# A change to a kernel

A Trainium2 kernel in raw Bass. Each change is traced through the code before it is run; then its result is given, and at the end why.

## The inputs

The reference program's inputs, by name, type and shape:

~~~text
L0_attn_hidden_states: float32 [8, 512, 512]
L0_attn_w_q: float32 [512, 512]
L0_attn_w_kv: float32 [64, 512]
L0_attn_w_proj: float32 [512, 512]
L0_attn_b_proj: float32 [512]
L0_ffn_gate_w: float32 [32, 512]
L0_ffn_gate_bias: float32 [32]
L0_ffn_fc1_w: float32 [256, 512]
L0_ffn_fc2_w: float32 [512, 256]
L0_ffn_w1: float32 [32, 256, 256]
L0_ffn_w2: float32 [32, 256, 256]
L0_ffn_shared_up_w: float32 [1024, 512]
L0_ffn_shared_down_w: float32 [512, 1024]
~~~

## The kernel

This version passes the check below. Parts that the changes do not touch are left out, as marked.

~~~python
import numpy as np
import concourse.bass as bass
from concourse import mybir
from contextlib import ExitStack
F32 = mybir.dt.float32
F32R = mybir.dt.float32r
U32 = mybir.dt.uint32
I32 = mybir.dt.int32
ALU = mybir.AluOpType
ACT = mybir.ActivationFunctionType
AX = mybir.AxisListType
P = 128
B, S, D = 8, 512, 512
T = B * S
TB = S // P
G = T // P
KC = D // P
NH, HD = 16, 32
LAT, INTER, E = 256, 256, 32
NG, GE = 4, 8
# ... lines 21 to 25 left out
FG = LAT + E
# ... lines 27 to 33 left out
WIDTHS = dict(ident=P, tri=P, mask=S, cosq=S, sinq=S, cosk=S, sink=S, token=G, earlier=NG * NG, tile=9, lane=1, spare=1)
# ... lines 35 to 43 left out
def at(i, per, n):
    return i * per + (BASE + n)
def three(pe, out, lhs, rhs, first, last):
    (lh, ll), (rh, rl) = lhs, rhs
    pe.matmul(out, ll, rh, start=first, stop=False)
    pe.matmul(out, lh, rl, start=False, stop=False)
    return pe.matmul(out, lh, rh, start=False, stop=last)
# ... lines 51 to 68 left out
def front(nc, x, consts, fc1g, xnt_hi, xnt_lo, xh, xlo, rows, cst, logits, spare, weights):
    with ExitStack() as ctx:
        def sb(name, shape, dt=F32):
            return ctx.enter_context(nc.sbuf_tensor(name, shape, dt))
        def sem(name):
            return ctx.enter_context(nc.semaphore(name))
        R = 2
        ident = cst[:, COL["ident"]]
        wst = spare[:, 0:KC * FG].rearrange("p (c n) -> p c n", c=KC)
        whi = sb("f_whi", [P, KC, FG], F32R)
        wlo = sb("f_wlo", [P, KC, FG], F32R)
        xt = [sb(f"f_xt{u}", [P, TB, D]) for u in range(R)]
        hi, lo = [sb("f_hi", [P, KC, S], F32R), xh], [sb("f_lo", [P, KC, S], F32R), xlo]
# ... lines 82 to 89 left out
        pt = [ctx.enter_context(nc.psum_tensor(f"f_pt{c}", [P, S], F32)) for c in range(KC)]
        pf = [ctx.enter_context(nc.psum_tensor(f"f_pf{i}", [P, S], F32)) for i in range(TB)]
# ... lines 92 to 114 left out
        def first(i):
# ... lines 116 to 119 left out
        def _(sp):
            for s_ in xnt_saved:
                sp.sem_inc(s_, 16 * BASE)
            def load(i, u):
                if not first(i):
# ... lines 125 to 132 left out
            def store_halves(i, u):
# ... lines 134 to 136 left out
                for half_of, to in ((hi, xnt_hi), (lo, xnt_lo)):
                    sp.dma_start(to[bass.ds(group(i, u), 1)].rearrange("a p c s -> (a p) c s"),
# ... lines 139 to 144 left out
        def _(act):
# ... lines 146 to 150 left out
            act.dma_start(ident, consts[:, COL["ident"]]).then_inc(ident_in, 16)
            act.dma_start(cst[:, P:NCONST], consts[:, P:NCONST]).then_inc(cst_in, 16)
            act.wait_ge(w_in, 16)
            nc.scalar.activation(whi[:, :, :], wst[:, :, :], ACT.Copy).then_inc(whi_made, 1)
# ... lines 155 to 157 left out
            def high(i, u):
                act.wait_ge(xnt_done, after(i, u, TB, TB))
                if not first(i):
                    act.wait_ge(xnt_saved[u % R], stored(i, u - R))
                act.wait_ge(fc_done, after(i, u - R, TB, TB))
                for c in range(KC):
                    nc.scalar.activation(hi[u % R][:, c, :], pt[c][:, :], ACT.Copy).then_inc(hi_made, 1)
            def latent(i, u):
                if not first(i):
                    act.wait_ge(xl_saved[u % R], xl_stored(i, u - R))
                act.wait_ge(lg_made, after(i, u - R, TB, TB))
                for t in range(TB):
                    act.wait_ge(fc_done, after(i, u, TB, t + 1))
                    nc.scalar.activation(xl[u % R][:, t, :], pf[t][:, 0:FG], ACT.Copy).then_inc(xl_made, 1)
# ... lines 172 to 174 left out
            def high_pieces(i, u):
                for k in range(*PIECES_OF[i * R + u]):
                    act.wait_ge(piece_in[k % UNDER_WAY], 16 * (k // UNDER_WAY + 1))
                    nc.scalar.activation(part(2, PIECES[k]), part(1, PIECES[k]), ACT.Copy).then_inc(piece_hi_made, 1)
# ... lines 179 to 186 left out
        def _(pe):
# ... lines 188 to 190 left out
            def turn(i, u):
                pe.wait_ge(lo_made, after(i, u, KC, 0))
                for t in range(TB):
                    pe.wait_ge(xn_made, after(i, u, TB, t + 1))
                    for c in range(KC):
                        mm = pe.transpose(pt[c][:, t * P:(t + 1) * P], xn[:, t, c * P:(c + 1) * P], ident)
                    mm.then_inc(xnt_done, 1)
            def multiply(i, u):
                if first(i) and u == 0:
                    pe.wait_ge(wlo_made, 1)
                pe.wait_ge(lo_made, after(i, u, KC, KC))
                for t in range(TB):
                    pe.wait_ge(xl_made, after(i, u - 1, TB, t + 1))
                    for c in range(KC):
                        tok = slice(t * P, (t + 1) * P)
                        mm = three(pe, pf[t][:, 0:FG], (hi[u % R][:, c, tok], lo[u % R][:, c, tok]),
                                   (whi[:, c, :], wlo[:, c, :]), c == 0, c == KC - 1)
                    mm.then_inc(fc_done, 1)
            in_a_row(((1, turn), (2, multiply)), B, R)
        @block.vector
        def _(dve):
# ... lines 212 to 241 left out
            def low(i, u):
                dve.wait_ge(fc_done, after(i, u - R, TB, TB))
                if not first(i):
                    dve.wait_ge(xnt_saved[u % R], stored(i, u - R))
                for c in range(KC):
                    dve.wait_ge(hi_made, after(i, u, KC, c + 1))
                    nc.vector.tensor_tensor(lo[u % R][:, c, :], pt[c][:, :], hi[u % R][:, c, :].bitcast(F32),
# ... lines 249 to 255 left out
            nc.vector.tensor_tensor(wlo[:, :, :], wst[:, :, :], whi[:, :, :].bitcast(F32), ALU.subtract).then_inc(wlo_made, 1)
# ... lines 257 to 266 left out
COUNT_SLOT, RANK_SLOTS = 8, (10, 11)
class Routing:
    def __init__(self, nc, sb, sem, bias, logits, rows, slots_sb, pads_sb, empty, xs, experts_dram, shifts_dram, cst,
# ... lines 270 to 273 left out
        self.bank = one_bank
# ... lines 275 to 311 left out
    def save_tables(self, sp):
        sp.wait_ge(self.expert_made, 1)
        for at_, of in ((EXPERT_AT, self.expert_i), (DUE_AT, self.due_i)):
            sp.dma_start(self.experts_dram[at_:at_ + 3 * P].rearrange("(p q) -> p q", p=P), of).then_inc(self.expert_saved, 16)
# ... lines 316 to 325 left out
    def exponentials(self, act):
# ... lines 327 to 329 left out
        nc.scalar.activation(self.ones_r[:, :], self.ones, ACT.Copy).then_inc(self.rounded, 1)
        nc.scalar.activation(self.tri_r[:, :], self.cst[:, COL["tri"]], ACT.Copy).then_inc(self.rounded, 1)
    def blocks(self, a):
        return a.rearrange("p (b r) e -> p b r e", r=SHIFT_BLOCK)
    def count_tokens(self, pe):
# ... lines 335 to 337 left out
        out = self.bank[:, 0:NBLOCK * E].rearrange("p (b e) -> p b e", e=E)
# ... lines 339 to 341 left out
    def rank(self, pe, h):
# ... lines 343 to 345 left out
        out = self.bank.rearrange("p (b r e) -> p b r e", r=SHIFT_BLOCK, e=E)
# ... lines 347 to 362 left out
    def add_groups(self, dve):
# ... lines 364 to 367 left out
        first, second = biased.rearrange("p g (n e) -> p (g n) e", e=GE), None
        large, small = self.large, self.small
        while n:
            to = [a[:, 0:G * NG * n].rearrange("p (m e) -> p m e", e=n) for a in (large, small)]
            lower, upper = first[:, :, 0:n], first[:, :, n:2 * n]
            if second is None:
                nc.vector.tensor_tensor(to[0], lower, upper, ALU.max)
                link(nc.vector.tensor_tensor(to[1], lower, upper, ALU.min))
            else:
                between = other[:, :, :].rearrange(flat)[:, 0:G * NG * n].rearrange("p (m e) -> p m e", e=n)
                nc.vector.tensor_tensor(to[0], lower, upper, ALU.max)
                nc.vector.tensor_tensor(between, lower, upper, ALU.min)
                link(nc.vector.tensor_tensor(to[1], second[:, :, 0:n], second[:, :, n:2 * n], ALU.max))
                link(nc.vector.tensor_tensor(to[1], between, to[1], ALU.max))
            first, second = to
# ... lines 383 to 386 left out
        link(nc.vector.tensor_tensor(self.first_g, first.rearrange("p m e -> p (m e)"), second.rearrange("p m e -> p (m e)"), ALU.add))
# ... lines 388 to 392 left out
        earlier = (self.cst[:, COL["earlier"]].rearrange("p (a b) -> p a b", a=NG).unsqueeze(1)
                   .broadcast_to([P, G, NG, NG]))
# ... lines 395 to 404 left out
    def find_largest(self, dve):
        for g in range(G):
            last = self.nc.vector.max(self.top8[:, g, :], self.biased[:, g, :])
        self.link(dve, last)
    def mark_largest(self, dve, h):
        for g in range(h * G // 2, (h + 1) * G // 2):
            last = self.nc.vector.match_replace(out=self.other[:, g, :], in_to_replace=self.top8[:, g, :],
                                                in_values=self.biased[:, g, :], imm_value=BIG)
        self.link(dve, last)
# ... lines 414 to 437 left out
    def lay_out(self, dve):
        nc, link = self.nc, lambda ins: self.link(dve, ins)
        for z in self.tiles:
            last = nc.vector.memset(z[:, 0:16], 0.0)
        dve.wait_ge(self.counted, 1)
        link(nc.vector.tensor_copy(self.count, self.bank[:, (NBLOCK - 1) * E:NBLOCK * E]))
# ... lines 444 to 453 left out
    def place(self, dve, h):
# ... lines 455 to 459 left out
        link(nc.vector.tensor_tensor(self.value, self.bank.rearrange("p (g e) -> p g e", e=E),
# ... lines 461 to 463 left out
        for g in range(G // 2):
            last = nc.vector.max(self.top8[:, h * G // 2 + g, :], self.value[:, g, :])
        link(last)
# ... lines 467 to 483 left out
                                     cst[:, COL["tile"]].unsqueeze(2).broadcast_to([P, 9, E]), ALU.is_le))
        link(nc.vector.tensor_reduce(expert_f, self.owner, AX.X, ALU.add))
        link(nc.vector.tensor_scalar(expert_f, expert_f, float(E - 1), None, ALU.min))
        link(nc.vector.tensor_copy(self.expert_i, expert_f[:, 0:3]))
        for n in range(2):
            link(nc.vector.tensor_tensor(due_f[:, 3 * n:3 * n + 3], expert_f[:, 0:3], expert_f[:, 3 * n + 3:3 * n + 6], ALU.subtract))
            link(nc.vector.tensor_scalar(due_f[:, 3 * n:3 * n + 3], due_f[:, 3 * n:3 * n + 3], 2.0, float(E << n), ALU.is_ge, ALU.mult))
        link(nc.vector.tensor_tensor(due_f[:, 0:3], due_f[:, 0:3], due_f[:, 3:6], ALU.add))
        link(nc.vector.tensor_tensor(self.due_i, due_f[:, 0:3], expert_f[:, 0:3], ALU.add))
        link(nc.vector.tensor_scalar(self.shift_i, self.expert_i, 1, HALF_SUMS.bit_length() - 1,
                                     ALU.bitwise_and, ALU.logical_shift_left))
        link(nc.vector.tensor_copy(self.shift_f, self.shift_i))
        nc.vector.tensor_copy(self.end_i, self.end).then_inc(self.expert_made, 1)
NSLOT = NH + 2
PACE = (B - 1) * NH * TB // (G // 2)
HC = NH // KC
SHALF = S // 2
ROWS = [3, 2, 1, 0]
QR = HC + 1
SPC = [0, 128, 384, 768]
NSP = 10 * P
PROJ_AT = 13
PTC = {0: (0, 0), 1: (512, 128), 3: (896, 384), 2: (1024, 256)}
def q_slot(n):
    return (n - 1) * HC
Q_AT = {q_slot(n): n for n in range(1, KC)}
U_ORDER = []
for _s in range(NH):
    U_ORDER.append(f"up{_s}")
# ... lines 513 to 518 stand in the diff
U_AT = {n: k for k, n in enumerate(U_ORDER)}
def middle(nc, sems, x, bproj, xnt_hi, xnt_lo, xh, xlo, rows, wq, wkv, wproj, wup, wdown, cst, slots_sb, pads_sb, empty, xs, sums, partial,
           logits, biased, picked, ot_flat, bias, experts_dram, shifts_dram, wproj_dram):
    with ExitStack() as ctx:
        def sb(name, shape, dt=F32):
            return ctx.enter_context(nc.sbuf_tensor(name, shape, dt))
        def sem(name):
            return sems.enter_context(nc.semaphore(name))
        def pb(name):
            return ctx.enter_context(nc.psum_tensor(name, [P, S], F32))
        ident = cst[:, COL["ident"]]
        mask = cst[:, COL["mask"]]
        tables = {"q": (cst[:, COL["cosq"]], cst[:, COL["sinq"]]), "k": (cst[:, COL["cosk"]], cst[:, COL["sink"]])}
        (wkv_hi, wkv_lo), (down_hi, down_lo) = [[w.rearrange("p (c n) -> p c n", c=c) for w in pair]
                                                for pair, c in ((wkv, KC), (wdown, SC))]
        (wq_hi, wq_lo), (up_hi, up_lo) = [[w.rearrange("p (n c m) -> p n c m", c=KC, m=P) for w in pair] for pair in (wq, wup)]
        proj_raw, proj_hi, proj_lo = wproj
        kv = sb("m_kv", [P, S])
        with ExitStack() as over:
            q = over.enter_context(nc.sbuf_tensor("m_q", [P, S], F32))
        qlo = sb("m_qlo", [P, S], F32R)
        rot = sb("m_rot", [P, S])
        qhi = sb("m_qhi", [P, S], F32R)
        qs = sb("m_qs", [96, QR, S], F32R)
        ks = sb("m_ks", [96, S], F32R)
        vals = sb("m_vals", [P, TB, HD])
        sc = sb("m_sc", [P, 2, NSP])
        low = sb("m_low", [P, 2, TB])
        total = sb("m_total", [P, 2, TB])
        inv = sb("m_inv", [P, 2, TB])
        ot = ot_flat[:, :].rearrange("p (c s) -> p c s", c=KC)
        with ExitStack() as over:
            pt = over.enter_context(nc.sbuf_tensor("m_pt", [P, HC, NSP], F32))
        sb("m_first", [P, HC * NSP - 2 * KC * S])
        oh, ol = (sb(f"m_o{n}", [P, KC, S], F32R) for n in ("h", "l"))
        relu = sb("m_relu", [P, SHALF])
        sq = sb("m_sq", [P, SHALF])
        sq_parts = sb("m_sq_parts", [P, 2, 2, SHALF], F32R)
        sqhi, sqlo = sq_parts[:, 0, :, :], sq_parts[:, 1, :, :]
        res = sb("m_res", [P, TB, D])
        bp = sb("m_bp", [P, D])
        row = [sb(f"m_row{u}", [P, ROW]) for u in range(2)]
        psS = [pb(f"m_psS{i}") for i in range(2)]
# ... lines 562 to 567 stand in the diff
        qk_copied, hi_made = sem("m_qk_copied"), sem("m_hi_made")
        exp_done, relu_made, sqhi_made = sem("m_exp_done"), sem("m_relu_made"), sem("m_sqhi_made")
        ta_out, tb_out, o_out = sem("m_ta_out"), sem("m_tb_out"), sem("m_o_out")
        rot_step, rotated, lo_made, v_made = sem("m_rot_step"), sem("m_rotated"), sem("m_lo_made"), sem("m_v_made")
        s_out, inv_made, scaled = sem("m_s_out"), sem("m_inv_made"), sem("m_scaled")
        sq_made, sqlo_made, res_made, y_out = sem("m_sq_made"), sem("m_sqlo_made"), sem("m_res_made"), sem("m_y_out")
        xh_in, xlo_in, bp_in, res_in = sem("m_xh_in"), sem("m_xlo_in"), sem("m_bp_in"), sem("m_res_in")
        qs_in = [[sem(f"m_qs_in{u}_{j}") for j in range(HC)] for u in range(2)]
        saved = sem("m_saved")
        row_in = [sem(f"m_row_in{u}") for u in range(2)]
        sent = [sem(f"m_sent{u}") for u in range(2)]
        zeroed = sem("m_zeroed")
        pads_sent = sem("m_pads_sent")
        proj_in, proj_hi_made, proj_lo_made = sem("m_proj_in"), sem("m_proj_hi_made"), sem("m_proj_lo_made")
        oh_made, ol_made = sem("m_oh_made"), sem("m_ol_made")
        routing = Routing(nc, sb, sem, bias, logits, rows, slots_sb, pads_sb, empty, xs, experts_dram, shifts_dram, cst,
                          ot_flat[:, :], biased, picked[:, 0, :, :], picked[:, 1, :, :], [r[:, :] for r in row], psO[:, :])
        all_sent, tables_saved = sem("m_all_sent"), sem("m_tables_saved")
        NQ = 3 * 16
        def stacked(b, c):
            return b * (2 * NQ) + (16 * BASE + NQ * (c // 2 + c % 2))
        def queries_before(b, name):
            c = int(name[1:])
            return before(b if c else b + 1, c)
        def before(b, c):
            return (b, c - 1) if c else (b - 1, KC - 1)
        def sp_program(sp):
            def load_tokens(b, h):
                tok = slice(h * SHALF, (h + 1) * SHALF)
                for to, src, landed in ((xh, xnt_hi, xh_in), (xlo, xnt_lo, xlo_in)):
                    sp.dma_start(to[:, :, tok].bitcast(F32),
                                 src[bass.ds(b, 1)].rearrange("a p c s -> (a p) c s")[:, :, tok]).then_inc(landed, 16)
            def stack(b, c, turn):
                sp.wait_ge(hi_made, at(turn, NQK, QK_AT[f"q{c}"] + 1))
                sp.sem_inc(sp_passed, 1)
                def move(j, k, src):
                    sp.dma_start(qs[k * HD:(k + 1) * HD, (b * NH + c * HC + j) % QR, :].bitcast(F32),
                                 src[j * HD:(j + 1) * HD, :].bitcast(F32)).then_inc(qs_in[c % 2][j], 16)
                for j in range(HC):
                    if b * NH + c * HC + j >= QR:
                        sp.wait_ge(s_done, at(b, NH * TB, TB * (c * HC + j + 1 - QR)))
                    move(j, 0, qhi)
                    move(j, 1, qhi)
                    if j == 0:
                        sp.wait_ge(lo_made, at(turn, NQK, QK_AT[f"q{c}"] + 1))
                    move(j, 2, qlo)
            for j in range(HC):
# ... lines 615 to 619 left out
            def turn(b, last):
# ... lines 621 to 628 left out
                if not last:
                    sp.wait_ge(u_done, at(b, NU, U_AT["q3"] + 1))
# ... lines 631 to 634 left out
                if not last:
                    sp.wait_ge(u_done, at(b, NU, U_AT["up15"] + 1))
# ... lines 637 to 672 left out
                                       empty[:, 0:LAT].unsqueeze(1).broadcast_to([P, 2, LAT])).then_inc(zeroed, 16)
                pool.wait_ge(row_in[g % 2], 16 * (g // 2 + 1))
                pool.sem_inc(pool_passed, 1)
                for k in range(TOPK):
                    scatter(g, k)
                    if k == TOPK // 2 - 1 and g + 1 < G:
                        if g >= 1:
                            pool.wait_ge(sent[(g + 1) % 2], 16 * TOPK * ((g + 1) // 2))
                        load(g + 1)
                fill(g)
            for u in range(2):
                pool.wait_ge(sent[u], 16 * TOPK * G // 2)
            pool.wait_ge(pads_sent, 16 * G)
            pool.wait_ge(zeroed, 16 * len(sums) * (1 + G // 2))
            pool.sem_inc(all_sent, 1)
        def act_program(act, load_first_rows):
            for s_ in (exp_done, relu_made, sqhi_made, ta_out, tb_out, o_out):
                act.sem_inc(s_, BASE)
            act.sem_inc(qk_copied, BASE - 2)
            act.sem_inc(hi_made, BASE - 2)
            act.sem_inc(saved, 16 * BASE)
            def copy_out(b, name):
                act.wait_ge(u_done, at(b, NU, U_AT[name] + 1))
                if name == "kv":
                    act.wait_ge(v_made, at(b, 1, 0))
                    act.wait_ge(lo_made, at(b, NQK, QK_AT["kv"] + 1 - NQK))
                else:
                    bb, cc = queries_before(b, name)
# ... lines 701 to 707 stand in the diff
                    act.wait_ge(s_done, at(b, NH * TB, NH * TB))
                    nc.scalar.activation(ks[:, :], kv[0:96, :], ACT.Copy).then_inc(hi_made, 1)
                else:
                    c = int(name[1:])
                    bb, cc = before(b if c else b + 1, c)
                    for j in range(HC):
                        act.wait_ge(qs_in[cc % 2][j], stacked(bb, cc))
                    nc.scalar.activation(qhi[:, :], q[:, :], ACT.Copy).then_inc(hi_made, 1)
            routing.exponentials(act)
            for name in ("q0", "kv"):
                copy_out(-1, name)
            for name in ("q0", "kv"):
                high(-1, name)
            def batch(b, first):
                def exps(h, i):
                    k = h * TB + ROWS.index(i)
                    act.wait_ge(s_out, at(b, NH * TB, k + 1))
                    if i == ROWS[0]:
                        act.wait_ge(inv_made, at(b, NH, h - 1))
                    cols = sc[:, h % 2, SPC[i]:SPC[i] + (i + 1) * P]
                    nc.scalar.activation(cols, cols, ACT.Exp, bias=low[:, h % 2, i:i + 1], scale=-1.0,
                                         accum_out=total[:, h % 2, i:i + 1]).then_inc(exp_done, 1)
                def tb(h):
                    act.wait_ge(t_done, at(b, 3 * NH, 3 * h + 2))
                    nc.scalar.activation(pt[:, h % HC, 512:1024], psT[1][:, :], ACT.Copy).then_inc(tb_out, 1)
                def ta(h, c):
                    act.wait_ge(t_done, at(b, 3 * NH, 3 * h + (1 if c == 0 else 3)))
                    if c == 0:
# ... lines 736 to 742 stand in the diff
                    if first and c == 1:
                        act.wait_ge(routing.tagged_saved, 16)
                    if c == KC - 1:
                        for k in range(c):
                            nc.scalar.activation(oh[:, k, :], ot[:, k, :], ACT.Copy).then_inc(oh_made, 1)
                        act.sem_inc(o_out, 1)
                        nc.scalar.activation(oh[:, c, :], psO[:, :], ACT.Copy).then_inc(oh_made, 1)
                        return
                    nc.scalar.activation(ot[:, c, :], psO[:, :], ACT.Copy).then_inc(o_out, 1)
                def shared(s):
                    act.wait_ge(u_done, at(b, NU, U_AT[f"up{s}"] + 1))
                    act.wait_ge(sq_made, at(b, NH, s))
                    act.wait_ge(sqhi_made, at(b, NH, s))
                    nc.scalar.activation(relu[:, :], psU[:, 0:SHALF], ACT.Relu).then_inc(relu_made, 1)
                    act.wait_ge(relu_made, at(b, NH, s + 1))
                    act.wait_ge(y_step, at(b, NH, s - 1))
                    nc.scalar.activation(sqhi[:, s % 2, :], relu[:, :], ACT.Square).then_inc(sqhi_made, 1)
                for s in range(NSLOT):
                    t = s - 1
                    if s < NH:
                        for i in ROWS:
                            exps(s, i)
                    if s == 2 and not first:
                        store(b - 1, 1, at(b, 8, 0))
                    if 0 <= t < NH:
                        ta(t, 0)
                    if s < NH:
                        shared(s)
                    if s > HC and s % HC == 1:
                        keep(s // HC - 1)
                    if first and PROJ_AT <= s < PROJ_AT + KC:
                        act.wait_ge(proj_in, 16)
                        c = s - PROJ_AT
                        nc.scalar.activation(proj_hi[:, c, :], proj_raw[:, c, :], ACT.Copy).then_inc(proj_hi_made, 1)
                    if s - 2 in Q_AT:
# ... lines 778 to 786 stand in the diff
                    high(b, "q0")
                    high(b, "kv")
                else:
                    act.wait_ge(all_sent, 1)
                    load_first_rows(act)
                store(b, 0, at(b, 8, 6))
            def store(b, half, added):
                act.wait_ge(y_out, added)
                act.dma_start(partial[bass.ds(b * S + half * SHALF, SHALF), :].rearrange("(i p) d -> p i d", p=P),
                              res[:, 2 * half:2 * half + 2, :]).then_inc(saved, 16)
            for b in range(B):
                batch(b, b == 0)
            store(B - 1, 1, at(B, 8, 0))
        def dve_program(dve):
            dve.sem_inc(rot_step, BASE - 2 * 3)
            dve.sem_inc(rotated, BASE - 2)
            dve.sem_inc(lo_made, BASE - 2)
            dve.sem_inc(v_made, BASE - 1)
            for s_ in (s_out, inv_made, scaled, sq_made, sqlo_made, res_made, y_out):
                dve.sem_inc(s_, BASE)
            def rotate(b, name, parts=(0, 1)):
                n = QK_AT[name]
                x_ = kv[0:96, :] if name == "kv" else q[:, :]
                r_ = rot[0:96, :] if name == "kv" else rot[:, :]
                cos, sin = (a[0:96, :] if name == "kv" else a for a in tables["k" if name == "kv" else "q"])
                if 0 in parts:
                    dve.wait_ge(qk_copied, at(b, NQK, n + 1))
                    dve.wait_ge(rotated, at(b, NQK, n))
                    dve.sem_inc(dve_passed, 1)
                    nc.vector.stream_shuffle(r_, x_, [(i + HD // 2) % HD for i in range(HD)]).then_inc(rot_step, 1)
                    dve.wait_ge(rot_step, at(b, 3 * NQK, 3 * n + 1))
                    nc.vector.tensor_tensor(x_, x_, cos, ALU.mult).then_inc(rot_step, 1)
                if 1 in parts:
                    nc.vector.tensor_tensor(r_, r_, sin, ALU.mult).then_inc(rot_step, 1)
                    dve.wait_ge(rot_step, at(b, 3 * NQK, 3 * n + 3))
                    nc.vector.tensor_tensor(x_, x_, r_, ALU.add).then_inc(rotated, 1)
            def low_part(b, name):
                dve.wait_ge(hi_made, at(b, NQK, QK_AT[name] + 1))
                dve.wait_ge(rotated, at(b, NQK, QK_AT[name] + 1))
                if name == "kv":
                    nc.vector.tensor_tensor(ks[HD:2 * HD, :], kv[HD:2 * HD, :], ks[HD:2 * HD, :].bitcast(F32),
                                            ALU.subtract).then_inc(lo_made, 1)
                else:
                    c = int(name[1:])
                    bb, cc = before(b if c else b + 1, c)
                    for j in range(HC):
                        dve.wait_ge(qs_in[cc % 2][j], stacked(bb, cc))
                    nc.vector.tensor_tensor(qlo[:, :], q[:, :], qhi[:, :].bitcast(F32), ALU.subtract).then_inc(lo_made, 1)
            def place_values(b):
                dve.wait_ge(u_done, at(b, NU, U_AT["vt"] + 1))
                dve.wait_ge(pv_done, at(b, KC, KC))
                nc.vector.tensor_copy(vals[:, :, :],
                                      psU[:, :].rearrange("p (t n) -> p t n", n=P)[:, :, 3 * HD:4 * HD]
                                      ).then_inc(v_made, 1)
            routing.sigmoid(dve)
            routing.add_groups(dve)
            for name in ("q0", "kv"):
                rotate(-1, name)
            for name in ("q0", "kv"):
                low_part(-1, name)
            place_values(-1)
            def batch(b, first):
                def mask_and_min(h, i):
# ... lines 850 to 857 left out
                    nc.vector.tensor_tensor_reduce(out=sc[:, h % 2, SPC[i]:SPC[i] + n], in0=psS[k % 2][:, 0:n],
                                                   in1=mask[:, S - n:S], scale=1.0, scalar=3.0e38, op0=ALU.add,
                                                   op1=ALU.min, accum_out=low[:, h % 2, i:i + 1]).then_inc(s_out, 1)
                def scale(h):
# ... lines 862 to 864 left out
                    for i in range(TB):
                        cols = sc[:, h % 2, SPC[i]:SPC[i] + (i + 1) * P]
                        last = nc.vector.tensor_scalar(cols, cols, inv[:, h % 2, i:i + 1], None, ALU.mult)
                    last.then_inc(scaled, 1)
                def shared(s):
                    dve.wait_ge(relu_made, at(b, NH, s + 1))
# ... lines 871 to 877 left out
                for s in range(NSLOT):
# ... lines 879 to 883 left out
                    if s - 1 in Q_AT:
                        rotate(b, f"q{Q_AT[s - 1]}", (0,))
# ... lines 886 to 888 left out
                    if s in (0, 1) and not first:
# ... lines 890 to 893 left out
                    if s - 2 in Q_AT:
                        rotate(b, f"q{Q_AT[s - 2]}", (1,))
                    if s < NH:
                        scale(s)
                    if s - 2 in Q_AT:
                        low_part(b, f"q{Q_AT[s - 2]}")
                    if first and PROJ_AT < s <= PROJ_AT + KC:
# ... lines 901 to 904 left out
                    if first:
# ... lines 906 to 916 left out
                        if s == COUNT_SLOT:
                            routing.lay_out(dve)
                        if s in RANK_SLOTS:
                            routing.place(dve, RANK_SLOTS.index(s))
# ... lines 921 to 925 left out
                for c in range(KC):
                    dve.wait_ge(oh_made, b * KC + c + 1)
                    nc.vector.tensor_tensor(ol[:, c, :], psO[:, :] if c == KC - 1 else ot[:, c, :], oh[:, c, :].bitcast(F32),
                                            ALU.subtract).then_inc(ol_made, 1)
                if b < B - 1:
                    rotate(b, "q0")
                    low_part(b, "q0")
                    rotate(b, "kv")
                    low_part(b, "kv")
                add_result(b, 4)
                add_result(b, 5)
                if b < B - 1:
                    place_values(b)
            def add_bias(b, i):
                dve.wait_ge(res_in, b * 16 + 16)
                if b == 0:
                    dve.wait_ge(bp_in, 16)
                nc.vector.tensor_tensor(res[:, i, :], res[:, i, :], bp[:, :], ALU.add).then_inc(res_made, 1)
            def add_result(b, n):
                k, i = n % 8 // 2, n % 2
                if k < 2:
                    dve.wait_ge(y_step, at(b, NH, 8 * k + 8))
                    dve.wait_ge(res_made, at(b, TB, TB))
                else:
                    dve.wait_ge(y_done, at(b, 4, n // 8 * 4 + 2 * k + i - 3))
                    dve.wait_ge(y_out, at(b, 8, n - 3))
                r_ = res[:, 2 * (k % 2) + i, :]
                nc.vector.tensor_tensor(r_, psY[i][:, :], r_, ALU.add).then_inc(y_out, 1)
            for b in range(B):
                batch(b, b == 0)
            add_result(B, -2)
            add_result(B, -1)
        def pe_program(pe):
            for s_ in (s_done, t_done, pv_done, y_step, y_done):
# ... lines 960 to 980 stand in the diff
                project(b, f"q{n}", wq_hi[:, n, :, :], wq_lo[:, n, :, :])
            def turn_values(b):
                bank_free(b, "vt")
                pe.wait_ge(rotated, at(b, NQK, QK_AT["kv"] + 1))
                for i in range(TB):
                    mm = pe.transpose(psU[:, i * P:(i + 1) * P], kv[:, i * P:(i + 1) * P], ident)
                mm.then_inc(u_done, 1)
            queries(-1, 0)
            project(-1, "kv", wkv_hi, wkv_lo)
            turn_values(-1)
            def batch(b, first):
                def up(s):
                    tok = slice(s // 8 * SHALF, (s // 8 + 1) * SHALF)
                    bank_free(b, f"up{s}")
                    for c in range(KC):
                        mm = three(pe, psU[:, 0:SHALF], (up_hi[:, s % 8, c, :], up_lo[:, s % 8, c, :]),
                                   (xh[:, c, tok], xlo[:, c, tok]), c == 0, c == KC - 1)
                    mm.then_inc(u_done, 1)
                def down(s):
                    pe.wait_ge(sqhi_made, at(b, NH, s + 1))
                    pe.wait_ge(sqlo_made, at(b, NH, s + 1))
                    if s % 8 == 0:
                        pe.wait_ge(y_out, at(b, 8, s // 8 * 2))
                    for i in range(2):
                        tok = slice(i * P, (i + 1) * P)
                        mm = three(pe, psY[i][:, :], (sqhi[:, s % 2, tok], sqlo[:, s % 2, tok]),
                                   (down_hi[:, s % 8, :], down_lo[:, s % 8, :]), s % 8 == 0, s % 8 == 7)
                    mm.then_inc(y_step, 1)
                def scores(h, i):
                    k = h * TB + ROWS.index(i)
                    c = h // HC
                    if i == ROWS[0]:
                        pe.wait_ge(qs_in[c % 2][h % HC], stacked(b, c))
                        if h == 0:
                            pe.wait_ge(lo_made, at(b, NQK, 0))
                            pe.wait_ge(hi_made, at(b, NQK, 0))
                    pe.wait_ge(s_out, at(b, NH * TB, k - 1))
                    n = max((i + 1) * P, 2 * P)
                    pe.matmul(psS[k % 2][:, 0:n], qs[:, (b * NH + h) % QR, i * P:(i + 1) * P], ks[:, 0:n],
                              start=True, stop=True).then_inc(s_done, 1)
                def transposes(h, g):
                    if g == 0:
                        pe.wait_ge(scaled, at(b, NH, h + 1))
                        pe.wait_ge(ta_out, at(b, 2 * NH, 2 * h))
# ... lines 1025 to 1044 stand in the diff
                            if b == 0 and c == 2:
                                pe.wait_ge(routing.rank_read, 2)
                            if c == 0:
                                pe.wait_ge(v_made, at(b, 1, 0))
                                if b > 0:
# ... lines 1050 to 1057 stand in the diff
                                           start=(j == 0), stop=(j == 2), tile_position=(0, n * HD))
                    if j == 2:
                        mm.then_inc(pv_done, 1)
                for s in range(NSLOT):
                    t = s - 1
                    if s < NH:
                        scores(s, ROWS[0])
                        scores(s, ROWS[1])
                    if s >= 2:
                        down(s - 2)
                    if s in (0, 1) and not first:
                        attention_result(b, 2 + s - 4)
                    if s < NH:
                        scores(s, ROWS[2])
                        scores(s, ROWS[3])
                    if 0 <= t < NH:
                        transposes(t, 0)
                    if s > HC and s % HC == 1:
                        values(s // HC - 1, (0, 1, 3, 2))
                    if s < NH:
# ... lines 1078 to 1086 stand in the diff
                    if first and s in RANK_SLOTS:
                        pe.wait_ge(o_out, at(b, KC, 2))
                        routing.rank(pe, RANK_SLOTS.index(s))
                if b < B - 1:
                    queries(b, 0)
                    project(b, "kv", wkv_hi, wkv_lo)
                pe.wait_ge(ol_made, (b + 1) * KC)
                if first:
                    pe.wait_ge(proj_lo_made, KC)
                attention_result(b, 0)
                attention_result(b, 1)
                if b < B - 1:
                    turn_values(b)
            def attention_result(b, n):
                pe.wait_ge(y_out, at(b, 8, n // 4 * 8 + n % 4 + 3))
                tok = slice(n % 4 * P, (n % 4 + 1) * P)
                for c in range(KC):
                    mm = three(pe, psY[n % 2][:, :], (oh[:, c, tok], ol[:, c, tok]), (proj_hi[:, c, :], proj_lo[:, c, :]), c == 0, c == KC - 1)
                mm.then_inc(y_done, 1)
            for b in range(B):
                batch(b, b == 0)
            attention_result(B, -2)
            attention_result(B, -1)
        ends = dict(u_done=(u_done, BASE - 3 + NU * (B - 1) + U_AT["up15"] + 4), q_done=(u_done, BASE - 3 + NU * (B - 1) + U_AT["q3"] + 4),
                    values_done=(pv_done, at(B - 1, KC, KC)), tables_saved=(tables_saved, 1), copied=(o_out, at(B - 1, KC, KC)),
                    masked=(s_out, at(B - 1, NH * TB, NH * TB)), added=(y_out, at(B - 1, 8, 8)),
                    saved=(saved, 16 * (BASE + 2 * B)), results=(y_done, at(B - 1, 4, 4)))
        return sp_program, pool_program, act_program, dve_program, pe_program, ends
NR = 16
# ... lines 1116 to 1121 left out
def experts(nc, sems, ends, w1, w2, fc2, cst, experts_dram, shifts_dram, xs, both_sums, sums, partial, out):
    with ExitStack() as ctx:
        def sb(name, shape, dt=F32):
            return ctx.enter_context(nc.sbuf_tensor(name, shape, dt))
        def sem(name):
            return sems.enter_context(nc.semaphore(name))
        def pb(name):
            return ctx.enter_context(nc.psum_tensor(name, [P, S], F32))
        ident = cst[:, COL["ident"]]
# ... lines 1131 to 1157 left out
        xt_made, ht_made, relu_made, y_made = sem("e_xt_made"), sem("e_ht_made"), sem("e_relu_made"), sem("e_y_made")
# ... lines 1159 to 1171 left out
        def first(i, u, n):
            return isinstance(i, int) and i * PER + u < n
        def load_rows(act, i, u):
            if not first(i, u, NR):
# ... lines 1176 to 1230 left out
        def act_program(act):
# ... lines 1232 to 1239 left out
            def turned_x(i, u):
                if u in FC2_AT:
                    act.wait_ge(fc2_in, 16)
                    c = FC2_AT.index(u)
                    nc.scalar.activation(fc2_hi[:, c, :], fc2_raw[:, c, :], ACT.Copy).then_inc(fc2_hi_made, 1)
                act.wait_ge(x_turned, num(i, u, 1))
                act.wait_ge(h_done, num(i, u, -1))
                nc.scalar.activation(xt[u % 2][:, :], psX[u % 2][:, 0:LAT], ACT.Copy).then_inc(xt_made, 1)
            def copy_w1(i, u):
# ... lines 1249 to 1251 left out
                nc.scalar.activation(w1_of[u % 2][:, :], w_f[:, bass.ds(e * (2 * W), W)], ACT.Copy).then_inc(w1_copied, 1)
            def square(i, u):
                act.wait_ge(relu_made, num(i, u, 1))
# ... lines 1255 to 1257 left out
            def high(g):
# ... lines 1259 to 1261 left out
                nc.scalar.activation(yhi[g % 2][:, :], psX[g % 2][:, 0:LAT], ACT.Copy).then_inc(yhi_made, 1)
# ... lines 1263 to 1271 left out
        def dve_program(dve):
            for s_ in (relu_made, y_made):
# ... lines 1274 to 1278 left out
            def rectify(i, u):
# ... lines 1280 to 1286 left out
                nc.vector.tensor_scalar(relu[u % 2][:, :], psH[u % 2][:, 0:INTER], 0.0, None, ALU.max).then_inc(relu_made, 1)
            def weigh(i, u):
                packed = dve.value_load(table[0:1, bass.ds(i * PER + (DUE_AT + u), 1)], min_val=0, max_val=4 * E - 1)
                e = packed % E
                if not first(i, u, NY):
                    landed(dve, i, u - NY)
                for n, two_on in ((2, packed // E % 2), (3, packed // (2 * E))):
                    if not first(i, u, n + FLIGHT):
                        dve.wait_ge(added[(u - n) % FLIGHT], two_on * 16 + 16 * ((u - n) // FLIGHT))
                    elif u >= n:
# ... lines 1297 to 1329 left out
        def pool_program(pool):
            def add(i, u):
                pool.wait_ge(y_made, num(i, u, 1))
                pool.wait_ge(where_made, num(i, u, 1))
                if not first(i, u, FLIGHT):
# ... lines 1335 to 1344 left out
        def pe_program(pe):
# ... lines 1346 to 1349 left out
            def turn_x(i, u):
                pe.wait_ge(row_in[u % NR], i * (16 * PER // NR) + 16 * (u // NR + 1))
                for c in range(LC):
                    mm = pe.transpose(psX[u % 2][:, c * P:(c + 1) * P], row[u % NR][:, c * P:(c + 1) * P], ident)
                mm.then_inc(x_turned, 1)
# ... lines 1355 to 1357 left out
            def hidden(i, u):
                pe.wait_ge(xt_made, num(i, u, 1))
                pe.wait_ge(w1_copied, num(i, u, 1))
                pe.wait_ge(relu_made, num(i, u, -1))
                for k in range(IC):
                    for c in range(LC):
                        mm = pe.matmul(psH[u % 2][:, k * P:(k + 1) * P], w1_of[u % 2][:, c * INTER + k * P:c * INTER + (k + 1) * P],
                                       xt[u % 2][:, c * P:(c + 1) * P], start=(c == 0), stop=(c == LC - 1))
                mm.then_inc(h_done, 1)
            def result(i, u):
                if first(i, u, 1):
# ... lines 1369 to 1372 left out
                for c in range(IC):
                    mm = pe.matmul(psY[u % 2][:, 0:LAT], ht[u % 2][:, c * P:(c + 1) * P],
                                   w_f[:, bass.ds(e * (2 * W) + (W + c * LAT), LAT)], start=(c == 0), stop=(c == IC - 1))
                mm.then_inc(y_done, 1)
            in_a_row(((2, load_expert), (0, turn_x), (1, hidden), (2, result)), SLOT_TILES, PER)
            def turn(g):
# ... lines 1379 to 1383 left out
                for c in range(LC):
                    mm = pe.transpose(psX[g % 2][:, c * P:(c + 1) * P], total[g % 2][:, c * P:(c + 1) * P], ident)
                mm.then_inc(turned, 1)
            def multiply(g):
# ... lines 1388 to 1394 left out
                for c in range(LC):
                    tok = slice(c * P, (c + 1) * P)
                    mm = three(pe, psY[g % 2][:, :], (yhi[g % 2][:, tok], ylo[g % 2][:, tok]),
                               (fc2_hi[:, c, :], fc2_lo[:, c, :]), c == 0, c == LC - 1)
                mm.then_inc(done, 1)
# ... lines 1400 to 1405 left out
def constant_table():
    c = np.zeros((P, NCONST), np.float32)
    p = np.arange(P)
    c[:, COL["ident"]] = np.eye(P)
# ... lines 1410 to 1431 left out
def build(nc, x, w_fc1_gate, gate_bias, wq, wkv, wproj, bproj, wup, wdown, w1, w2, wfc2, consts, out):
# ... lines 1433 to 1441 left out
    with ExitStack() as ctx:
        cst = ctx.enter_context(nc.sbuf_tensor("cst", [P, NCONST], F32))
        sems = ctx.enter_context(ExitStack())
        with ExitStack() as inner:
            def sb(name, shape, dt=F32):
                return inner.enter_context(nc.sbuf_tensor(name, shape, dt))
# ... lines 1448 to 1461 left out
            xh, xlo = (sb(n, [P, KC, S], F32R) for n in ("xh", "xlo"))
            ot = sb("ot", [P, KC * S])
            logits, biased = (proj_raw[:, 2 * n:2 * n + 2, :].rearrange("p c n -> p (c n)").rearrange("p (g e) -> p g e", e=E) for n in range(2))
            front(nc, x, consts, w_fc1_gate, xnt_hi, xnt_lo, xh, xlo, rows, cst, logits,
                  front_spare[:, :, :].rearrange("p c n -> p (c n)"), {n: (w, raw[n], *halves[n]) for n, w in named})
            attention = middle(nc, sems, x, bproj, xnt_hi, xnt_lo, xh, xlo, rows, halves["wq"], halves["wkv"], (proj_raw, proj_hi, proj_lo), halves["wup"], halves["wdown"],
# ... lines 1468 to 1497 left out
def kernel(L0_attn_hidden_states, L0_attn_w_q, L0_attn_w_kv, L0_attn_w_proj, L0_attn_b_proj, L0_ffn_gate_w,
# ... lines 1499 to 1504 left out
    kv = a(L0_attn_w_kv)
    arrays = {
# ... lines 1507 to 1510 left out
        "wkv": columns(np.concatenate([kv[:HD], kv[:HD], kv[:HD], kv[HD:]], 0).T, KC),
# ... lines 1512 to 1526 left out
~~~

## The check

Each version is built for the chip and then run in the instruction-level simulator with its race detector on. The run must end, and the outputs must be finite and agree with the reference within bounds. A version can fail by a data race, a semaphore race, a deadlock, NaN or inf, wrong values, a read of memory that it has not written, or a refusal by the build. The simulator fills memory that was never written with NaN and refuses most reads of bytes that still belong to an earlier tile.

## Change 1, to the kernel above

~~~diff
--- before.py
+++ after.py
@@ -513,6 +513,10 @@
     if _s in Q_AT:
         U_ORDER.append(f"q{Q_AT[_s]}")
 U_ORDER += ["q0", "kv", "vt"]
+U_Q_SLOTS = [q_slot(n) for n in range(2, KC)]
+ROUTING_SLOTS = range(COUNT_SLOT, RANK_SLOTS[-1] + 2)
+THIRD_IN_O = {(first, s - 1) for first in (False, True) for s in range(1, NH + 1)
+              if (s == 1 or s % HC != 1) and not (first and s in ROUTING_SLOTS)}
 QK_AT = {"q1": 0, "q2": 1, "q3": 2, "q0": 3, "kv": 4}
 NQK = len(QK_AT)
 NU = len(U_ORDER)
@@ -562,6 +566,7 @@
         psT = [pb(f"m_psT{i}") for i in range(2)]
         psO, psU = pb("m_psO"), pb("m_psU")
         psY = [pb(f"m_psY{i}") for i in range(2)]
+        bank_of = {"q0": psS[0], "q1": psT[1], "q2": psU, "q3": psU, "kv": psU}
         dve_passed, pool_passed, sp_passed = sem("m_dve_passed"), sem("m_pool_passed"), sem("m_sp_passed")
         u_done, s_done, t_done, pv_done = sem("m_u_done"), sem("m_s_done"), sem("m_t_done"), sem("m_pv_done")
         y_step, y_done = sem("m_y_step"), sem("m_y_done")
@@ -701,7 +706,7 @@
                     for j in range(HC):
                         act.wait_ge(qs_in[cc % 2][j], stacked(bb, cc))
                     act.wait_ge(lo_made, at(b, NQK, QK_AT[name] if name in ("q2", "q3") else 0 if name == "q1" else QK_AT["q3"] + 1))
-                nc.scalar.activation((kv if name == "kv" else q)[:, :], psU[:, :], ACT.Copy).then_inc(qk_copied, 1)
+                nc.scalar.activation((kv if name == "kv" else q)[:, :], bank_of[name][:, :], ACT.Copy).then_inc(qk_copied, 1)
             def high(b, name):
                 act.wait_ge(rotated, at(b, NQK, QK_AT[name] + 1))
                 if name == "kv":
@@ -736,7 +741,8 @@
                         act.wait_ge(pv_done, at(b, KC, h // HC))
                         nc.scalar.activation(pt[:, h % HC, 0:512], psT[0][:, :], ACT.Copy).then_inc(ta_out, 1)
                     else:
-                        nc.scalar.activation(pt[:, h % HC, 1024:1280], psT[0][:, 0:256], ACT.Copy).then_inc(ta_out, 1)
+                        of = psO if (b == 0, h) in THIRD_IN_O else psT[0]
+                        nc.scalar.activation(pt[:, h % HC, 1024:1280], of[:, 0:256], ACT.Copy).then_inc(ta_out, 1)
                 def keep(c):
                     act.wait_ge(pv_done, at(b, KC, c + 1))
                     act.wait_ge(y_done, at(b, 4, 0))
@@ -778,9 +784,10 @@
                         high(b, f"q{Q_AT[s - 2]}")
                     if 0 <= t < NH:
                         tb(t)
-                        ta(t, 2)
                     if s in Q_AT:
                         copy_out(b, f"q{Q_AT[s]}")
+                    if 0 <= t < NH:
+                        ta(t, 2)
                 if b < B - 1:
                     copy_out(b, "q0")
                     copy_out(b, "kv")
@@ -960,21 +967,27 @@
                 pe.sem_inc(s_, BASE)
             pe.sem_inc(u_done, BASE - 3)
             def bank_free(b, name):
-                k = U_AT[name]
-                last, back = (U_ORDER[k - 1], 0) if k else (U_ORDER[-1], 1)
-                if last.startswith("up"):
-                    pe.wait_ge(relu_made, at(b, NH, int(last[2:]) + 1))
-                elif last == "vt":
-                    pe.wait_ge(v_made, at(b, 1, 1 - back))
+                if name == "q0":
+                    pe.wait_ge(s_out, at(b, NH * TB, NH * TB))
+                elif name == "q1":
+                    pe.wait_ge(tb_out, at(b, NH, 0))
+                elif name == "up0":
+                    pe.wait_ge(v_made, at(b, 1, 0))
+                elif name == "vt":
+                    pe.wait_ge(qk_copied, at(b, NQK, QK_AT["kv"] + 1))
+                elif name == "kv":
+                    pe.wait_ge(relu_made, at(b, NH, NH))
+                elif name.startswith("up") and int(name[2:]) - 1 in U_Q_SLOTS:
+                    pe.wait_ge(qk_copied, at(b, NQK, QK_AT[f"q{Q_AT[int(name[2:]) - 1]}"] + 1))
                 else:
-                    pe.wait_ge(qk_copied, at(b, NQK, QK_AT[last] + 1))
+                    pe.wait_ge(relu_made, at(b, NH, int(name[2:]) if name.startswith("up") else q_slot(int(name[1:])) + 1))
             def project(b, name, whi, wlo):
                 bank_free(b, name)
                 if name == "q0" and b >= 0:
                     pe.wait_ge(xh_in, b * 32 + 32)
                     pe.wait_ge(xlo_in, b * 32 + 32)
                 for c in range(KC):
-                    mm = three(pe, psU[:, :], (whi[:, c, :], wlo[:, c, :]), (xh[:, c, :], xlo[:, c, :]),
+                    mm = three(pe, bank_of[name][:, :], (whi[:, c, :], wlo[:, c, :]), (xh[:, c, :], xlo[:, c, :]),
                                c == 0, c == KC - 1)
                 mm.then_inc(u_done, 1)
             def queries(b, n):
@@ -1025,20 +1038,28 @@
                         todo = [(0, 0, i) for i in range(4)]
                     elif g == 1:
                         pe.wait_ge(tb_out, at(b, NH, h))
+                        if h == 0:
+                            pe.wait_ge(qk_copied, at(b, NQK, QK_AT["q1"] + 1))
                         todo = [(1, 1, i) for i in range(1, 4)] + [(1, 3, 3)]
+                    elif (b == 0, h) in THIRD_IN_O:
+                        if h == 0 and b > 0:
+                            pe.wait_ge(ol_made, b * KC)
+                        elif h > 0:
+                            pe.wait_ge(o_out, at(b, KC, (h - 1) // HC))
+                        todo = [(2, 2, i) for i in range(2, 4)]
                     else:
                         pe.wait_ge(ta_out, at(b, 2 * NH, 2 * h + 1))
                         todo = [(0, 2, i) for i in range(2, 4)]
                     for bank, j, i in todo:
                         first, query = PTC[j]
                         to = (first + i * P - query) % 512
-                        mm = pe.transpose(psT[bank][:, to:to + P], sc[:, h % 2, SPC[i] + j * P:SPC[i] + (j + 1) * P], ident)
+                        mm = pe.transpose((*psT, psO)[bank][:, to:to + P], sc[:, h % 2, SPC[i] + j * P:SPC[i] + (j + 1) * P], ident)
                     mm.then_inc(t_done, 1)
                 def values(c, key_tiles):
                     last = HC * c + HC - 1
                     for j in key_tiles:
                         if j == 0:
-                            pe.wait_ge(ta_out, at(b, 2 * NH, 2 * last + 1))
+                            pe.wait_ge(ta_out, at(b, 2 * NH, 2 * last + 2))
                             pe.wait_ge(o_out, at(b, KC, c))
                             if b == 0 and c == 1:
                                 pe.wait_ge(routing.count_read, 1)
@@ -1050,8 +1071,6 @@
                                     pe.wait_ge(ol_made, b * KC)
                         elif j == 1:
                             pe.wait_ge(tb_out, at(b, NH, last + 1))
-                        elif j == 2:
-                            pe.wait_ge(ta_out, at(b, 2 * NH, 2 * last + 2))
                         first, query = PTC[j]
                         for n in range(HC):
                             mm = pe.matmul(psO[n * HD:(n + 1) * HD, query:S], vals[:, j, :], pt[:, n, first:first + S - query],
@@ -1078,9 +1097,10 @@
                         up(s)
                     if 0 <= t < NH:
                         transposes(t, 1)
-                        transposes(t, 2)
                     if s in Q_AT:
                         queries(b, Q_AT[s])
+                    if 0 <= t < NH:
+                        transposes(t, 2)
                     if first and s == COUNT_SLOT:
                         pe.wait_ge(o_out, at(b, KC, 1))
                         routing.count_tokens(pe)
~~~

### Trace

1. The hunks, in order.
- Constants: `U_Q_SLOTS` = [4, 8], `ROUTING_SLOTS` = 8..12, `THIRD_IN_O`.
- `bank_of`: q0 goes to `psS[0]`, q1 to `psT[1]`, q2, q3 and kv stay in `psU`.
- `copy_out` reads `bank_of[name]`.
- `ta(h, 2)` reads `psO[:, 0:256]` for heads in the set.
- ScalarE slot order: `tb(t)`, `copy_out`, `ta(t, 2)`.
- `bank_free` is rewritten by name; `project` writes `bank_of[name]`.
- `transposes`: g=1, h=0 waits on `qk_copied`; g=2 may write `psO`, with waits on `ol_made` or `o_out`.
- `values`: the `ta_out` wait for `2 * last + 2` moves from j=2 to j=0.
- TensorE slot order: `transposes(t, 1)`, `queries`, `transposes(t, 2)`.

2. The set. The excluded slots are s = 5, 9, 13, so h = 4, 8, 12 keep `psT[0]`. For b=0, s = 8..12 also excludes h = 7..11. So b=0 uses `psO` for h = 0,1,2,3,5,6,13,14,15, and later batches for all heads except 4, 8, 12. `PTC[2]` = (1024, 256) gives `to` = (1024+256-256)%512 = 0 for i=2 and 128 for i=3, matching the read of 0:256. Both engines test the same key. ScalarE may read PSUM.

3. Issue order of `u_done`. `Q_AT` = {0:1, 4:2, 8:3}. TensorE still issues up(s) before queries, so `U_AT` and the `u_done` counts hold. `t_done` still counts g = 0, 1, 2 per head, and `ta_out` still counts c=0, then c=2.

4. q0 in `psS[0]`. Does the projection overwrite scores that are not yet masked? `pe.wait_ge(s_out, at(b, NH * TB, NH * TB))` covers all 64 reads; for b=-1 it asks for BASE, which `dve.sem_inc(s_, BASE)` gives. Does scores(0, 3) of batch b+1, with k=0 in `psS[0]`, come before ScalarE has copied q0? It waits on `qs_in` at `stacked(b, 0)`. Those moves read `qhi`, which follows `hi_made`, `rotated` and `qk_copied` for q0. It also waits on `lo_made` at `at(b, NQK, 0)`, which includes kv, copied after q0. The order holds.

5. q1 in `psT[1]`. The last reader is tb(15) of batch b-1, and `tb_out` at `at(b, NH, 0)` counts it; for b=0 that value is BASE. The next writer is transposes(0, 1) in slot 1, held by `qk_copied` at `at(b, 5, 1)`. The counter starts at BASE-2 and the two early copies bring it to BASE, so q1 of b=0 makes BASE+1. That equals `at(0, 5, 1)`. The copy sits at the end of ScalarE's slot 0 and needs only `u_done` for q1 and earlier batch work, so no cycle forms.

6. The `psU` chain, write after read.
- up0 waits on `v_made` at `at(b, 1, 0)`, which is place_values(b-1), the reader of vt.
- up1: 0 is not in [4, 8], so it waits on `relu_made` count 1, the relu of up0. q1 no longer lies between them.
- q2 waits on relu count 4+1 = 5 (up4), and up5 on `qk_copied` for q2. q3 waits on relu count 9, and up9 on the copy of q3.
- kv waits on relu count 16 (up15); for b=-1 that is BASE.
- vt waits on the copy of kv.
Every write to the bank follows its last reader.

7. Does a third-group transpose overwrite `psO` before keep has read it? values(c) and keep(c) run at s = 4c+5 for c = 0, 1, 2 (s = 5, 9, 13), and c=3 at s=17. At s=5, t=4 uses `psT[0]`. h=5 waits on `o_out` at (5-1)//4 = 1, which is keep(0). h=6 and 7 wait on the same count. h=9..11 wait on 2, keep(1), and h=13..15 on 3, keep(2). For h=1..3 the count is 0. h=0 with b>0 waits on `ol_made` at b*4, the VectorE read of `psO` for c=3, which itself waited on `oh_made` for ScalarE's copy. That wait is needed because `act.sem_inc(o_out, 1)` fires before the copy, and TensorE passes it before h=1..3 in program order. ol(b-1) depends on values(3) at s=17 of the previous batch, so it cannot block.

8. Does transposes(h, 2) overwrite `psO[:, 0:256]` before ta(h-1, 2) has read it? The new branch has no `ta_out` wait. But transposes(h, 0), issued earlier in the same slot, has `pe.wait_ge(ta_out, at(b, 2 * NH, 2 * h))`. For h=1 that count is 2: ta(0,0) and ta(0,2). That wait stands ahead on TensorE's stream and closes the question for every h. The dropped wait `2 * h + 1` guarded `psT[0]`, which this branch does not write. The next write of `psT[0]`, transposes(h+1, 0), waits on count 2h+2, which includes ta(h, 0).

9. values(c) against ta(last, 2). For c=0, last = 3, and ta(3, 2) reads `psO`. The wait at j=0 is count 8, which includes it. ta(3, 2) runs at the end of ScalarE's slot 4 and needs `t_done` from transposes(3, 2), issued in TensorE's slot 4, before values in slot 5. It now follows copy_out(q2), which needs queries(b, 2), also in slot 4. The waits of copy_out on `qs_in` and `lo_made` concern q1, made in slot 2. For c=3, last = 15 and count 32 arrives in slot 16. The moved wait also covers the `pt[:, n, 1024:1280]` read at j=2.

10. Written-bits. The Trainium skill, PSUM — Partial Sum Buffer, states that a first matmul clears the bits over the bank in the quadrants it writes and then overwrites. values j=0 has `start=True`, query 0, and writes columns 0:512 on quadrant n for each n. Data left by the transposes is overwritten, and j = 1, 3, 2 accumulate on fresh values. The projections into `psS[0]` and `psT[1]` begin with `start=first` at c=0 over the full bank. No accumulation group is open in `psO` when a transpose lands, since values is issued whole.

11. Routing shares `psO` as `self.bank`. count_tokens runs at the end of TensorE's slot 8 and rank at slots 10 and 11. The last transposed use before count_tokens is h=6, written in slot 7 and read by ta(6, 2). transposes(7, 0) in slot 8 waits on `ta_out` count 14, which includes that read, and precedes count_tokens. After routing the first use is h=13 in slot 14. values(2) in slot 13 has waited on `rank_read` 2, and h=13 waits on keep(2). Heads 7..11 are excluded and h=12 falls on s=13. The bodies of count_tokens, rank and place are partly left out; no earlier printed routing line touches the bank.

12. Writes to `pt` by ta(h, 2) against values(c-1) reading the same slot: ta(h, 0), earlier on ScalarE, waits on `pv_done` at `h // HC`. The `sc` columns read by transposes(h, 2) are rewritten by mask_and_min(h+2), whose waits are left out; the number of `t_done` increments per head remains three. If that wait holds VectorE in slot h+2 until the later transposes(h, 2), TensorE issues those in slot h+1 behind queries, which needs only the relu of up(s), so no cycle appears.

13. Bank collisions. The same page warns that two engines on one bank and quadrant collide even on different columns. Each shared bank above is handed over by a wait on an engine-attached increment, or on a count that implies one.

14. Weighing. No printed line leaves an access unordered, and no wait asks for a count that fails to arrive. The riskiest new access is transposes(h, 2) writing `psO` after ta(h-1, 2) or after the c=3 readers. It is closed by `pe.wait_ge(ta_out, at(b, 2 * NH, 2 * h))` and `pe.wait_ge(ol_made, b * KC)`. The remaining risk lies in the routing and masking lines left out. The version should pass.

Verdict before the run: it passes the check (chance of passing: 82 in 100).

### Result

The version passed the check. It also gave the right result on a Trainium2 chip.

## Why change 1 passed

A near version failed with a data race:

~~~text
PsumBankConflict: PSUM bank conflict (core 0): Activation READ(m_psU) and the earlier PE WRITE(m_psU) both use PSUM bank 5, partitions 0-31, and nothing orders them: the earlier instruction is PE instruction #594 and engine Activation is only synchronized with PE instructions through #588.
Prior Instruction I-35478 :  PE Matmult out=[dt.float32@m_psU_set+384:[[512, 128], [1, 128]]] in=[dt.float32@cst_set:[[2875, 128], [1, 128]], dt.float32@m_sc_set+1024:[[2560, 128], [1, 128]]] start_tensor_calc=True stop_tensor_calc=True is_transpose=True tile_size=(128, 128) tile_position=(0, 0)  update:S[m_t_done]++1
[cut]
~~~

From that version to this one (the hunks that bear on the fault; 2 others are left out):

~~~diff
--- before.py
+++ after.py
@@ -515,4 +515,7 @@
 U_ORDER += ["q0", "kv", "vt"]
 U_Q_SLOTS = [q_slot(n) for n in range(2, KC)]
+ROUTING_SLOTS = range(COUNT_SLOT, RANK_SLOTS[-1] + 2)
+THIRD_IN_O = {(first, s - 1) for first in (False, True) for s in range(1, NH + 1)
+              if (s == 1 or s % HC != 1) and not (first and s in ROUTING_SLOTS)}
 QK_AT = {"q1": 0, "q2": 1, "q3": 2, "q0": 3, "kv": 4}
 NQK = len(QK_AT)
@@ -739,6 +742,6 @@
                         nc.scalar.activation(pt[:, h % HC, 0:512], psT[0][:, :], ACT.Copy).then_inc(ta_out, 1)
                     else:
-                        of = psT[0][:, 0:256] if h + 1 in U_Q_SLOTS else psU[:, 256:512]
-                        nc.scalar.activation(pt[:, h % HC, 1024:1280], of, ACT.Copy).then_inc(ta_out, 1)
+                        of = psO if (b == 0, h) in THIRD_IN_O else psT[0]
+                        nc.scalar.activation(pt[:, h % HC, 1024:1280], of[:, 0:256], ACT.Copy).then_inc(ta_out, 1)
                 def keep(c):
                     act.wait_ge(pv_done, at(b, KC, c + 1))
@@ -1040,13 +1042,17 @@
                             pe.wait_ge(qk_copied, at(b, NQK, QK_AT["q1"] + 1))
                         todo = [(1, 1, i) for i in range(1, 4)] + [(1, 3, 3)]
-                    elif h + 1 in U_Q_SLOTS:
+                    elif (b == 0, h) in THIRD_IN_O:
+                        if h == 0 and b > 0:
+                            pe.wait_ge(ol_made, b * KC)
+                        elif h > 0:
+                            pe.wait_ge(o_out, at(b, KC, (h - 1) // HC))
+                        todo = [(2, 2, i) for i in range(2, 4)]
+                    else:
                         pe.wait_ge(ta_out, at(b, 2 * NH, 2 * h + 1))
                         todo = [(0, 2, i) for i in range(2, 4)]
-                    else:
-                        todo = [(2, 2, i) for i in range(2, 4)]
                     for bank, j, i in todo:
                         first, query = PTC[j]
-                        to = (first + i * P - query) % 512 + (256 if bank == 2 else 0)
-                        mm = pe.transpose((*psT, psU)[bank][:, to:to + P], sc[:, h % 2, SPC[i] + j * P:SPC[i] + (j + 1) * P], ident)
+                        to = (first + i * P - query) % 512
+                        mm = pe.transpose((*psT, psO)[bank][:, to:to + P], sc[:, h % 2, SPC[i] + j * P:SPC[i] + (j + 1) * P], ident)
                     mm.then_inc(t_done, 1)
                 def values(c, key_tiles):
@@ -1054,5 +1060,5 @@
                     for j in key_tiles:
                         if j == 0:
-                            pe.wait_ge(ta_out, at(b, 2 * NH, 2 * last + 1))
+                            pe.wait_ge(ta_out, at(b, 2 * NH, 2 * last + 2))
                             pe.wait_ge(o_out, at(b, KC, c))
                             if b == 0 and c == 1:
~~~

The weak place is the bank that takes the third group of transposes. The Trainium skill, PSUM — Partial Sum Buffer, states the rule: two engines on one bank and quadrant collide even on different columns. The message applies the same rule.

The near version wrote that group to `psU[:, 256:512]` with no wait in its branch. The named write is `m_psU_set+384` from `m_sc_set+1024`: i=3 gives 128+256 = 384 and 768+256 = 1024, an even head. The message gives the reader only as a ScalarE read of `m_psU`; its instruction is cut. It is likely the Relu of `psU[:, 0:SHALF]` in `shared(s)`, whose only wait on this slot's TensorE work is `u_done` for `up(s)`. The gap from #588 to #594 fits four transposes of g=1 plus two of g=2. That Relu stands in the passing version too, where TensorE's next write of `psU` waits on `relu_made`.

The passing version uses `psO` and orders each handover. `pe.wait_ge(ta_out, at(b, 2 * NH, 2 * h))` covers the previous head's copy, `pe.wait_ge(o_out, at(b, KC, (h - 1) // HC))` covers `keep`, and `pe.wait_ge(ol_made, b * KC)` covers the c=3 readers. `values` waits for `2 * last + 2` before its first write. `THIRD_IN_O` leaves out h = 4, 8, 12, and h = 7 to 11 in batch 0.

The trace in hindsight. One claim in step 7 is false: the `ol_made` wait at h=0 is not needed for this order, because TensorE already passes `pe.wait_ge(ol_made, (b + 1) * KC)` at the end of the previous batch. Step 4 quotes its counts with the loop's own b; for batch b+1 they are `stacked(b + 1, 0)` and `at(b + 1, NQK, 0)`. The conclusions of both steps stand. Steps 7 to 9 decided it: they matched the transposes and `values`, as writers of `psO`, with waits on the bank's last readers. Step 13 stated the bank rule that the near version broke, and step 6 showed `psU` handed over by `relu_made`, `qk_copied` and `v_made`. Step 11 rested partly on the left-out bodies of `count_tokens`, `rank` and `place`, and step 12 guessed at the left-out waits of `mask_and_min`. The simulator run ended with no race or deadlock, which settles both doubts for the check, and the chip run gave the right result.

To carry over. When a TensorE output moves into a PSUM bank that already has another use, list every ScalarE and VectorE reader of that whole bank, not only of the columns written, and find the wait that orders each one against the new write.
